# Vector-engine FFN slot: down-projection accumulation factored into a helper and its place in the slot schedule revised

A Trainium2 kernel in raw Bass, reviewed for correctness before it was run.

## The reference

~~~python
import numpy as np
import jax
import jax.numpy as jnp
def _softmax(x, axis=-1):
    return jax.nn.softmax(x, axis=axis)
def _gelu(x):
    return jax.nn.gelu(x, approximate=True)
def _silu(x):
    return jax.nn.silu(x)
def _sigmoid(x):
    return jax.nn.sigmoid(x)
def _layernorm(x, axis=-1, eps=1e-05):
    m = jnp.mean(x, axis=axis, keepdims=True)
    v = jnp.var(x, axis=axis, keepdims=True)
    return (x - m) / jnp.sqrt(v + eps)
def _scatter_add(tgt, idx, src, axis=0):
    return tgt.at[idx].add(src)
def _segment_sum(src, seg, n):
    return jax.ops.segment_sum(src, seg, n)
kernel_name = 'mk_sandwich_d1_jaxref_r4_263028'
def setup_inputs(seed: int=0):
    np.random.seed(seed)
    _w = jnp.asarray
    def _L0_attn_setup():
        import jax, jax.numpy as jnp
        import numpy as np
        B, S, DM = (2, 512, 512)
        H, KVH, HD = (16, 4, 128)
        REP = H // KVH
        ROPE_BASE = 10000.0
        EPS = 1e-06
        def _rope_tables(seq_len, dim):
            inv_freq = 1.0 / ROPE_BASE ** (jnp.arange(0, dim, 2, dtype=jnp.float32) / dim)
            t = jnp.arange(seq_len, dtype=jnp.float32)
            freqs = jnp.outer(t, inv_freq)
            emb = jnp.concatenate([freqs, freqs], -1)
            return (jnp.cos(emb), jnp.sin(emb))
        def _rotate_half(x):
            d = x.shape[-1] // 2
            return jnp.concatenate([-x[..., d:], x[..., :d]], axis=-1)
        key = jax.random.key(seed)
        k0, k1, k2, k3, k4 = jax.random.split(key, 5)
        w = lambda k, o, i: jax.random.normal(k, (o, i), jnp.float32) * (1.0 / np.sqrt(i))
        return {'x': jax.random.normal(k0, (B, S, DM), jnp.float32), 'Wq': w(k1, H * HD, DM), 'Wk': w(k2, KVH * HD, DM), 'Wv': w(k3, KVH * HD, DM), 'Wo': w(k4, DM, H * HD)}
    _L0_attn_in = _L0_attn_setup()
    def _L0_ffn_setup():
        import jax, jax.numpy as jnp
        import numpy as np
        def _sparsify_2to4(h):
            B, S, I = h.shape
            g = h.reshape(B, S, I // 4, 4)
            a = jnp.abs(g)
            _, idx = jax.lax.top_k(a, 2)
            pos = jnp.arange(4)
            mask = (pos == idx[..., 0:1]) | (pos == idx[..., 1:2])
            return (g * mask.astype(g.dtype)).reshape(B, S, I)
        key = jax.random.key(seed)
        k1, k2, k3, k4 = jax.random.split(key, 4)
        B, S, H, I = (4, 512, 512, 2048)
        x = jax.random.normal(k1, (B, S, H), dtype=jnp.float32)
        w_gate = jax.random.normal(k2, (H, I), dtype=jnp.float32) / np.sqrt(H)
        w_up = jax.random.normal(k3, (H, I), dtype=jnp.float32) / np.sqrt(H)
        w_down = jax.random.normal(k4, (I, H), dtype=jnp.float32) / np.sqrt(I)
        return {'x': x, 'w_gate': w_gate, 'w_up': w_up, 'w_down': w_down}
    _L0_ffn_in = _L0_ffn_setup()
    _d = {'L0_attn_x': _L0_attn_in['x'], 'L0_attn_Wq': _L0_attn_in['Wq'], 'L0_attn_Wk': _L0_attn_in['Wk'], 'L0_attn_Wv': _L0_attn_in['Wv'], 'L0_attn_Wo': _L0_attn_in['Wo'], 'L0_ffn_w_gate': _L0_ffn_in['w_gate'], 'L0_ffn_w_up': _L0_ffn_in['w_up'], 'L0_ffn_w_down': _L0_ffn_in['w_down']}
    _x0 = _d['L0_attn_x']
    _d['L0_attn_x'] = jax.random.normal(jax.random.fold_in(jax.random.key(seed), 1), (2, 1024, 512), dtype=_x0.dtype)
    del _x0
    return _d
def reference(L0_attn_x, L0_attn_Wq, L0_attn_Wk, L0_attn_Wv, L0_attn_Wo, L0_ffn_w_gate, L0_ffn_w_up, L0_ffn_w_down):
    def _L0_attn_ref(x, Wq, Wk, Wv, Wo):
        import jax, jax.numpy as jnp
        import numpy as np
        B, S, DM = (2, 512, 512)
        H, KVH, HD = (16, 4, 128)
        REP = H // KVH
        ROPE_BASE = 10000.0
        EPS = 1e-06
        def _rope_tables(seq_len, dim):
            inv_freq = 1.0 / ROPE_BASE ** (jnp.arange(0, dim, 2, dtype=jnp.float32) / dim)
            t = jnp.arange(seq_len, dtype=jnp.float32)
            freqs = jnp.outer(t, inv_freq)
            emb = jnp.concatenate([freqs, freqs], -1)
            return (jnp.cos(emb), jnp.sin(emb))
        def _rotate_half(x):
            d = x.shape[-1] // 2
            return jnp.concatenate([-x[..., d:], x[..., :d]], axis=-1)
        bsz, seq_len, _ = x.shape
        q = (x @ Wq.T).reshape(bsz, seq_len, H, HD).transpose(0, 2, 1, 3)
        k = (x @ Wk.T).reshape(bsz, seq_len, KVH, HD).transpose(0, 2, 1, 3)
        v = (x @ Wv.T).reshape(bsz, seq_len, KVH, HD).transpose(0, 2, 1, 3)
        cos, sin = _rope_tables(seq_len, HD)
        cos, sin = (cos[None, None], sin[None, None])
        q = q * cos + _rotate_half(q) * sin
        k = k * cos + _rotate_half(k) * sin
        k = jnp.repeat(k, REP, axis=1)
        v = jnp.repeat(v, REP, axis=1)
        qf = jax.nn.elu(q) + 1.0
        kf = jax.nn.elu(k) + 1.0
        qf_t = qf.transpose(2, 0, 1, 3)
        kf_t = kf.transpose(2, 0, 1, 3)
        v_t = v.transpose(2, 0, 1, 3)
        def step(carry, inp):
            state, z = carry
            q_s, k_s, v_s = inp
            state = state + k_s[..., :, None] * v_s[..., None, :]
            z = z + k_s
            num = jnp.einsum('bhe,bhed->bhd', q_s, state)
            den = jnp.einsum('bhe,bhe->bh', q_s, z)[..., None] + EPS
            return ((state, z), num / den)
        init = (jnp.zeros((bsz, H, HD, HD), x.dtype), jnp.zeros((bsz, H, HD), x.dtype))
        _, out = jax.lax.scan(step, init, (qf_t, kf_t, v_t))
        out = out.transpose(1, 0, 2, 3).reshape(bsz, seq_len, H * HD)
        return out @ Wo.T
    def _L0_ffn_ref(x, w_gate, w_up, w_down):
        import jax, jax.numpy as jnp
        import numpy as np
        def _sparsify_2to4(h):
            B, S, I = h.shape
            g = h.reshape(B, S, I // 4, 4)
            a = jnp.abs(g)
            _, idx = jax.lax.top_k(a, 2)
            pos = jnp.arange(4)
            mask = (pos == idx[..., 0:1]) | (pos == idx[..., 1:2])
            return (g * mask.astype(g.dtype)).reshape(B, S, I)
        h = jax.nn.silu(jnp.einsum('bsh,hi->bsi', x, w_gate)) * jnp.einsum('bsh,hi->bsi', x, w_up)
        h_sparse = _sparsify_2to4(h)
        return jnp.einsum('bsi,ih->bsh', h_sparse, w_down)
    x = L0_attn_x
    x = x + _layernorm(_L0_attn_ref(_layernorm(x, axis=-1), L0_attn_Wq, L0_attn_Wk, L0_attn_Wv, L0_attn_Wo), axis=-1)
    x = x + _layernorm(_L0_ffn_ref(_layernorm(x, axis=-1), L0_ffn_w_gate, L0_ffn_w_up, L0_ffn_w_down), axis=-1)
    return x
_drawn_inputs = setup_inputs
def setup_inputs(seed=0):
    import zlib
    import numpy as np
    out = dict(_drawn_inputs(seed))
    spreads = {}
    factors = {}
    for name, (base, spread) in spreads.items():
        noise = np.random.default_rng([zlib.crc32(name.encode()), seed]).standard_normal(out[name].shape)
        drawn = base * np.exp(spread * noise) if base else spread * noise
        out[name] = jnp.asarray(drawn.astype(out[name].dtype))
    for name, factor in factors.items():
        out[name] = (out[name] * factor).astype(out[name].dtype)
    return out
~~~

## The kernel before

This version passed the check below.

Parts that the change does not touch are left out, as marked.

~~~python
from contextlib import ExitStack
import numpy as np
import concourse.bass as bass
from concourse import mybir
ALU = mybir.AluOpType
ACT = mybir.ActivationFunctionType
F32 = mybir.dt.float32
F32R = mybir.dt.float32r
BF16 = mybir.dt.bfloat16
P = 128
B, S, DM = 2, 1024, 512
KVH, REP = 4, 4
W = 512
KT = DM // P
TT = S // P
HALF = P // 2
NU = 4
SPU = 8
EPS_LN = 1e-5
EPS_DEN = 1e-6
VP = P + 2
RING_A, RING_F = 5, 4
A_PRO, A_UNIT = 6, 10
F_PRO, F_UNIT = 8, 12
T_SLOT = NU * SPU
T_ITEM = 5 * 2 * NU
T_KV = 2 * 2 * NU
T_STEP = 2 * NU
T_STATE = 7 * NU
W_DVE = {0: 1, 1: 2, 4: 3}
W_POOL = {2: 1, 3: 2, 5: 3, 6: 4, 7: 5, 8: 6, 9: 7}
T_WPOOL_A = A_PRO + len(W_POOL) * (NU - 1) + 2
T_WDVE = len(W_DVE) * (NU - 1) + 2
T_WACT_A = A_PRO + 10 * (NU - 1) + 4
T_W_F = F_PRO + F_UNIT * (NU - 1) + 4
KINDS = ("in", "mid", "out")
def jobs(b, layer, n):
    if n is None:
        return []
    found = []
    if layer == 0:
        if b < B and n in (-5, -4):
            found += [("in", b, 4 + 2 * (n + 5)), ("in", b, 5 + 2 * (n + 5))]
        if b > 0 and n == -5:
            found.append(("out", b - 1, TT - 1))
        if b < B and 27 <= n <= 31:
            found.append(("mid", b, n - 27))
# ... lines 48 to 56 left out
    return found
def jobs_before(b, layer, n):
    if n is None:
        return []
    if layer == 0 and n == -5:
# ... lines 62 to 64 left out
    else:
        found = jobs(b, layer, n - 1)
    return [job for job in found if job[0] != "out"]
def turned(kind, b, t):
    return b * 2 * TT + (TT if kind == "mid" else 0) + t
def item_of(m):
    return m + 5 + max(0, (m + 1) // 4 + (1 if m >= -1 else 0))
def key_item_of(m):
    return item_of(m) + 1
def build(nc, x, wq, wk, wv, wo, wg, wu, wd, cos_t, sin_t, causal, eye, out):
    with ExitStack() as ctx:
        def sb(name, shape, dtype=F32):
            return ctx.enter_context(nc.sbuf_tensor(name, shape, dtype))
        def sem(name):
            return ctx.enter_context(nc.semaphore(name))
        Xh = sb("x_hi", [P, KT, S], F32R)
        Xl = sb("x_lo", [P, KT, S], F32R)
        Y = sb("y_acc", [P, TT, DM])
# ... lines 83 to 118 left out
        YF = scr[:, 0:8, :]
# ... lines 120 to 125 left out
        def xt_in(b, t):
            if b == 0 or t >= 4:
                return scr[:, 4 + t, :]
            return stage[:, 4, :] if t == 2 else xr[:, t % 2, :]
        xn_mid = [scr[:, 0, :], scr[:, 1, :]]
        bank = [ctx.enter_context(nc.psum_tensor(f"bank{i}", [P, W], F32)) for i in range(8)]
        psS, psQ, psK, psO, psD, psY, psSt, psT = bank
        psG, psU, psYF = bank[0:2], [bank[3], bank[2]], bank[4:6]
        def psX(kind, t):
            return ([psK, psT] if kind == "mid" and t < 4 else bank[6:8])[t % 2]
# ... lines 136 to 145 left out
        pool_wf = sem("pool_wf")
        ld_in = [sem(f"ld_in{t}") for t in range(TT)]
        ld_mid = [sem(f"ld_mid{i}") for i in range(2)]
        st_out = sem("st_out")
# ... lines 150 to 195 left out
        pe_u = sem("pe_u")
        pe_d = sem("pe_d")
        act_sg = sem("act_sg")
        act_ab = sem("act_ab")
# ... lines 200 to 203 left out
        dve_hl = sem("dve_hl")
        yf_ok = sem("yf_ok")
        pool_hl = sem("pool_hl")
        block = ctx.enter_context(nc.Block())
        def need(eng, s, b, total, U, per_unit, k):
            if isinstance(U, int):
                k, U = k + U * per_unit, None
                if k <= 0:
                    return
# ... lines 213 to 216 left out
        def first_a_pieces(b, layer, n):
            if n is None or (layer == 0 and n >= 0):
                return []
            if b == 0:
# ... lines 221 to 224 left out
        def first_f(layer, n):
            if layer == 0:
                return [n - 28] if n is not None and n >= 28 else []
            return [6, 7] if n == 0 else []
        w_of_piece_f = [0, 4, 1, 5, 2, 6, 3, 7]
        def q_tile(s, n):
            return {-4: psS, -3: psO, -2: psD}.get(n, psQ)
        def walk_a(eng, b, slot):
            for s in range(-5, 2):
                slot(b, 0, s, s)
            with eng.Fori(0, NU - 1) as U:
                for s in range(2, 2 + SPU):
                    slot(b, U, s, None)
            for s in range(2, 2 + SPU):
                slot(b, NU - 1, s, SPU * (NU - 1) + s)
        def walk_f(eng, b, slot):
            for s in range(0, 5):
                slot(b, 0, s, s)
            with eng.Fori(0, NU - 1) as U:
                for s in range(5, 5 + SPU):
                    slot(b, U, s, None)
            for s in range(5, 5 + SPU):
                slot(b, NU - 1, s, SPU * (NU - 1) + s)
        def exists(n, low, high):
            return n is None or low <= n <= high
        @block.sync
        def _(sp):
            def x_in(b, t):
                if b > 0:
# ... lines 254 to 259 left out
                    else:
                        sp.wait_ge(dve_res, b * TT)
                sp.dma_start(xt_in(b, t), x[b, t * P:(t + 1) * P, :]).then_inc(ld_in[t], 16)
            def x_mid(b, t):
                if t >= 2:
                    sp.wait_ge(dve_res, b * TT + t - 1)
                elif b > 0:
                    sp.wait_ge(pe_xt, turned("in", b, TT))
                sp.dma_start(xr[:, t % 2, :], x[b, t * P:(t + 1) * P, :]).then_inc(ld_mid[t % 2], 16)
            def tables(b):
# ... lines 270 to 273 left out
            def piece_a(b, U, i, src):
                before = i - RING_A
                r, u = before - A_PRO, U
                if i >= A_PRO and r < 0 and not (isinstance(U, int) and U == 0):
                    r, u = r + A_UNIT, U - 1
                if i < A_PRO or r < 0:
                    if before >= 0:
                        sp.wait_ge(pool_w, b * T_WPOOL_A + before + 1)
# ... lines 282 to 288 left out
            def unit_a(b, U, last):
                for j in range(4):
                    piece_a(b, U, A_PRO + j, wo[U, j])
                if not last:
                    for i, src in enumerate([wq[U + 1, 0], wq[U + 1, 1], wq[U + 1, 2], wq[U + 1, 3],
                                             wk[U + 1], wv[U + 1]]):
# ... lines 295 to 301 left out
            def unit_f(b, U, last):
                for j in range(4):
                    piece_f(b, U, F_PRO + j, wd[U, j])
                if not last:
                    for j in range(4):
                        piece_f(b, U, F_PRO + 4 + 2 * j, wg[U + 1, j])
                        piece_f(b, U, F_PRO + 5 + 2 * j, wu[U + 1, j])
            def store(b, t):
                sp.wait_ge(pool_out, b * TT + t + 1)
                sp.dma_start(out[b, t * P:(t + 1) * P, :], Y[:, t, :]).then_inc(st_out, 16)
            first_a = [wq[0, 0], wq[0, 1], wq[0, 2], wq[0, 3], wk[0], wv[0]]
# ... lines 313 to 324 left out
            for b in range(B):
# ... lines 326 to 347 left out
                if b + 1 == B:
                    unit_f(b, NU - 1, True)
                    for t in range(TT):
                        store(b, t)
                else:
# ... lines 353 to 362 left out
                    store(b, 1)
                    for t in range(4, TT):
                        x_in(b + 1, t)
                    tables(b + 1)
                    for t in range(2, 4):
                        store(b, t)
                    for t in range(4, TT):
                        store(b, t)
            sp.wait_ge(st_out, B * TT * 16)
        @block.tensor
        def _(pe):
# ... lines 374 to 398 left out
            def queries(b, U, s, n):
                j = (s + 1) % 4
                if n is not None and n < -1:
                    pe.wait_ge(pool_w, b * T_WPOOL_A + j + 1)
                elif s == 3:
                    need(pe, dve_w, b, T_WDVE, U, 3, W_DVE[4])
                elif 4 <= s <= 6:
                    need(pe, pool_w, b, T_WPOOL_A, U, 7, A_PRO + W_POOL[s + 1])
                if n is None or n >= 0:
                    need(pe, dve_t1, b, T_ITEM, U, 10, item_of(s - 1) + 1)
                elif n == -1:
# ... lines 410 to 415 left out
                elif n == -2 and b > 0:
                    pe.wait_ge(yf_ok, b * (T_SLOT + 2) - 1)
                project(q_tile(s, n), j, ((s + 1) // 4 + 1) % 2).then_inc(pe_q, 1)
            def keys(b, U, s, n):
                if n is not None and n < 0:
                    pe.wait_ge(pool_w, b * T_WPOOL_A + 5)
                elif s == 6:
# ... lines 423 to 434 left out
            def slot_a(b, U, s, n):
                if exists(n, 29, 31) and n is not None:
                    scores(b, U, s, n)
                if exists(n, 1, 32):
# ... lines 439 to 451 left out
                    ins = pe.matmul(psD[:, :], ones[:, :], Sl[m % 2], start=False, stop=first, skip_group_check=True)
                    if not first:
                        need(pe, dve_stl, b, T_STATE, U, 7, 7 * mu + ms)
                        three(o3, Sth[:, 0, :], Stl[:, 0, :], big_h[:, par, :, t], big_l[:, par, :, t], False, True)
# ... lines 456 to 475 left out
                if n == -1:
                    pe.wait_ge(dve_xl, turned("in", b, TT))
                if n == 32:
                    pe.wait_ge(dve_xl, turned("mid", b, 4))
# ... lines 480 to 482 left out
                if exists(n, 0, 28):
                    scores(b, U, s, n)
                if n is not None and n >= 0:
                    for kind, jb, t in jobs_before(b, 0, n):
                        turn(kind, jb, t)
                if exists(n, 2, 33):
# ... lines 489 to 511 left out
                if s % 4 == 3 and exists(n, -1, 27):
                    if n is not None and n < 0:
                        pe.wait_ge(pool_w, b * T_WPOOL_A + 6)
                    elif s == 7:
                        need(pe, pool_w, b, T_WPOOL_A, U, 7, A_PRO + W_POOL[9])
                    need(pe, dve_t1, b, T_ITEM, U, 10, key_item_of(s - 1) + 1)
                    project(psK, 5, ((s + 1) // 4) % 2).then_inc(pe_kv, 1)
                if n is not None and n < 0:
                    for kind, jb, t in jobs_before(b, 0, n):
                        turn(kind, jb, t)
            def slot_f(b, U, s, n):
# ... lines 523 to 528 left out
                if n == 4:
                    pe.wait_ge(dve_xl, turned("mid", b, TT))
                if n == 5:
                    pe.wait_ge(y_ok, (b + 1) * (T_SLOT + 1))
                if exists(n, 0, 31):
                    if n is not None and n < 4:
                        pe.wait_ge(pool_wf, b * T_W_F + 2 * j + 2)
                    elif s >= 8 and s < 12:
# ... lines 537 to 541 left out
                    project(psU[s % 2], 4 + j, (s // 4) % 2).then_inc(pe_u, 1)
                for kind, jb, t in jobs_before(b, 1, n):
                    turn(kind, jb, t)
                if exists(n, 5, 36):
                    y = s - 5
                    d, ts = y // 4, y % 4
                    need(pe, yf_ok, b, T_SLOT + 2, U, SPU, y + 1)
                    for i in range(4):
                        if ts == 0 and i < 2:
# ... lines 551 to 553 left out
                        if s == 5:
                            need(pe, pool_wf, b, T_W_F, U, F_UNIT, F_PRO + i + 1)
                        ins = three(psYF[y % 2][:, :], big_h[:, d % 2, i, ts * P:(ts + 1) * P],
                                    big_l[:, d % 2, i, ts * P:(ts + 1) * P], Oh[:, i, :], Ol[:, i, :],
                                    i == 0, i == 3)
                    ins.then_inc(pe_d, 1)
                if n == 32 and b + 1 < B:
                    for q in (-5, -4, -3):
# ... lines 562 to 570 left out
        def _(act):
            copy = nc.scalar.copy
            def split_x(kind, b, t):
                ps = psX(kind, t)
                act.wait_ge(pe_xt, turned(kind, b, t) + 1)
# ... lines 576 to 598 left out
            def slot_a(b, U, s, n):
# ... lines 600 to 608 left out
                if n == -4 and b > 0:
                    act.wait_ge(pool_out, b * TT)
                if q_item:
                    need(act, pe_q, b, T_SLOT, U, SPU, m + 6)
                    need(act, dve_x, b, T_ITEM, U, 10, it)
                    turn_half(q_tile(m, n - 1 if n is not None else None))(rot).then_inc(act_rot, 1)
                if k_item:
                    need(act, pe_kv, b, T_KV, U, 4, 2 * ((s + 1) // 4) + 1)
                    need(act, pe_tr, b, T_KV, U, 4, 2 * ((s + 1) // 4))
                    turn_half(psK)(vT).then_inc(act_rot, 1)
                if n is not None and 29 <= n <= 31:
                    split_scores(b, U, s)
                if exists(n, 1, 32) and ms < SPU - 1:
# ... lines 622 to 640 left out
                if exists(n, 0, 28):
                    split_scores(b, U, s)
                for job in jobs_before(b, 0, n):
                    split_x(*job)
                if q_item:
                    need(act, dve_f, b, T_ITEM, U, 10, it + 1)
                    if m >= 3 or n is None:
                        need(act, pe_pv, b, T_SLOT, U, SPU, s)
                    copy(big_h[:, ((m + 1) // 4 + 1) % 2, (m + 1) % 4, :], fq).then_inc(act_fh, 1)
# ... lines 650 to 693 left out
            def slot_f(b, U, s, n):
# ... lines 695 to 714 left out
                if exists(n, 0, 31):
                    need(act, pe_g, b, T_SLOT, U, SPU, s + 1)
                    need(act, dve_h, b, T_SLOT, U, SPU, s)
                    nc.scalar.activation(sg, psG[s % 2][:, :], ACT.Silu).then_inc(act_sg, 1)
                for job in jobs_before(b, 1, n):
                    split_x(*job)
                if j == 0 and exists(n, 4, 32):
                    d = s // 4 - 1
# ... lines 723 to 727 left out
            for t in range(4):
                split_x("in", 0, t)
            for b in range(B):
                walk_a(act, b, slot_a)
                walk_f(act, b, slot_f)
        @block.vector
        def _(dve):
            def source(kind, b, t):
                return {"in": xt_in(b, t), "mid": Y[:, t, :], "out": YF[:, t, :]}[kind]
            def count(kind, b, t, second=False):
                return (b * TT + t) * (2 if kind == "mid" else 1) + second
            def variances(todo, second=False):
                for kind, b, t in todo:
                    if kind == "in":
                        dve.wait_ge(ld_in[t], (b + 1) * 16)
                    elif kind == "out":
                        dve.wait_ge(yf_ok, b * (T_SLOT + 2) + 2 + 24 + t + 1)
                    elif second:
                        dve.wait_ge(dve_res, b * TT + t + 1)
                    else:
                        dve.wait_ge(y_ok, b * (T_SLOT + 1) + 1 + 24 + t + 1)
                    dve.bn_stats(stat[kind][:, t % 2, :], source(kind, b, t)).then_inc(dve_stat[kind], 1)
                for kind, b, t in todo:
                    dve.wait_ge(dve_stat[kind], count(kind, b, t, second) + 1)
                    dve.bn_aggr(mv[kind][:, t % 2, :], stat[kind][:, t % 2, :]).then_inc(dve_var[kind], 1)
            def normalise(kind, b, t, dst, second=False):
# ... lines 754 to 756 left out
                return dve.tensor_scalar(dst, source(kind, b, t), mv[kind][:, t % 2, 0:1],
                                         rstd[kind][:, t % 2:t % 2 + 1], ALU.subtract, ALU.mult)
            def middle(todo):
                todo = [job for job in todo if job[0] != "in"]
                for kind, b, t in todo:
                    normalise(kind, b, t, source(kind, b, t)).then_inc(dve_norm[kind], 1)
                for kind, b, t in todo:
                    if kind == "mid":
                        dve.wait_ge(dve_norm[kind], b * TT + t + 1)
                        dve.wait_ge(ld_mid[t % 2], (b * TT + t) // 2 * 16 + 16)
                        dve.tensor_tensor(Y[:, t, :], Y[:, t, :], xr[:, t % 2, :], ALU.add).then_inc(dve_res, 1)
                variances([job for job in todo if job[0] == "mid"], second=True)
            def late(todo):
                for kind, b, t in todo:
                    if kind != "out":
                        xn = xt_in(b, t) if kind == "in" else xn_mid[t % 2]
                        normalise(kind, b, t, xn, second=kind == "mid").then_inc(dve_xn, 1)
            def split_x(kind, b, t):
                ps = psX(kind, t)
                dve.wait_ge(act_xh, turned(kind, b, t) + 1)
# ... lines 777 to 785 left out
                need(dve, pe_s, b, T_SLOT, U, SPU, s + 1)
                need(dve, pool_sl, b, T_SLOT, U, SPU, s)
                dve.tensor_tensor(Sf.rearrange("p (h t) -> p h t", h=4),
                                  psS[:, :].rearrange("p (h t) -> p h t", h=4),
                                  mask[:, :].rearrange("p (o t) -> p o t", o=1).to_broadcast([P, 4, P]),
                                  ALU.mult).then_inc(dve_sf, 1)
            def slot_a(b, U, s, n):
                m = s - 1
                it = item_of(m)
                mu, ms = m // SPU, m % SPU
                q_item = exists(n, -4, 27)
                k_item = m % 4 == 2 and exists(n, -1, 27)
                pstep = ((m + 1) // 4 + 1) % 2
                if n is not None and 29 <= n <= 31:
                    mask_scores(b, U, s, n)
                todo = jobs(b, 0, n)
                variances(todo)
                if n == -4:
                    dve.wait_ge(tab_ld, b * 32 + 32)
                if q_item:
                    need(dve, act_rot, b, T_ITEM, U, 10, it + 1)
                    dve.tensor_tensor(xq, q_tile(m, n - 1 if n is not None else None)[:, :], cosb[:, pstep, :], ALU.mult).then_inc(dve_t1, 1)
                    dve.tensor_tensor(rot, rot, sinb[:, pstep, :], ALU.mult).then_inc(dve_t2, 1)
                if k_item:
                    kstep = ((s + 1) // 4) % 2
                    need(dve, act_rot, b, T_ITEM, U, 10, it + 2)
                    dve.tensor_tensor(xk, psK[:, :], cosb[:, kstep, :], ALU.mult).then_inc(dve_t1, 1)
                    dve.tensor_tensor(vT, vT, sinb[:, kstep, :], ALU.mult).then_inc(dve_t2, 1)
                if q_item:
                    need(dve, dve_t2, b, T_ITEM, U, 10, it + 1)
                    dve.tensor_tensor(xq, xq, rot, ALU.add).then_inc(dve_x, 1)
                if k_item:
                    need(dve, dve_t2, b, T_ITEM, U, 10, it + 2)
                    dve.tensor_tensor(xk, xk, vT, ALU.add).then_inc(dve_x, 1)
                if exists(n, 0, 28):
                    mask_scores(b, U, s, n)
                if exists(n, 1, 32) and ms < SPU - 1:
                    need(dve, act_sth, b, T_STATE, U, 7, 7 * mu + ms + 1)
                    dve.tensor_tensor(Stl[:, 0, :], psSt[:, 0:P], Sth[:, 0, :].bitcast(F32), ALU.subtract)
                    dve.tensor_tensor(Stl[:, 1, :], psSt[:, P:P + 1].to_broadcast([P, P]),
                                      Sth[:, 1, :].bitcast(F32), ALU.subtract).then_inc(dve_stl, 1)
                if s % 4 == 0 and exists(n, 0, 28):
                    need(dve, act_kvh, b, T_KV, U, 4, 2 * (s // 4) + 1)
                    dve.tensor_tensor(Vl[:, :, :], psT[:, :].rearrange("p (c d) -> p c d", c=4),
                                      Vh[:, :, 0:P].bitcast(F32), ALU.subtract).then_inc(dve_kvl, 1)
                if exists(n, 1, 32):
                    need(dve, act_r0, b, T_SLOT, U, SPU, s)
                    dve.scalar_tensor_tensor(Tn, psD[:, :], EPS_DEN, r0, ALU.add, ALU.mult).then_inc(dve_T, 1)
                if q_item:
                    need(dve, act_exp, b, T_ITEM, U, 10, it + 1)
                    dve.tensor_scalar(Eq, Eq, 1.0, None, ALU.min).then_inc(dve_m, 1)
                if exists(n, 1, 32):
                    need(dve, dve_T, b, T_SLOT, U, SPU, s)
                    dve.scalar_tensor_tensor(Tn, Tn, 2.0, r0, ALU.subtract, ALU.mult).then_inc(dve_U, 1)
                if q_item:
                    need(dve, dve_m, b, T_ITEM, U, 10, it + 1)
                    need(dve, pool_fl, b, T_ITEM, U, 10, it)
                    dve.scalar_tensor_tensor(fq, xq, 0.0, Eq, ALU.max, ALU.add).then_inc(dve_f, 1)
                if k_item:
                    need(dve, act_exp, b, T_ITEM, U, 10, it + 2)
                    dve.tensor_scalar(Ek, Ek, 1.0, None, ALU.min).then_inc(dve_m, 1)
                if exists(n, 1, 32):
                    need(dve, dve_U, b, T_SLOT, U, SPU, s)
                    need(dve, pool_al, b, T_SLOT, U, SPU, m)
                    dve.scalar_tensor_tensor(of, Tn, -1.0, psO[:, :], ALU.mult, ALU.mult).then_inc(dve_a, 1)
                middle(todo)
                if k_item:
                    need(dve, dve_m, b, T_ITEM, U, 10, it + 2)
                    dve.scalar_tensor_tensor(kf, xk, 0.0, Ek, ALU.max, ALU.add).then_inc(dve_f, 1)
                for job in jobs_before(b, 0, n):
                    split_x(*job)
                late(todo)
                if s == 2 and exists(n, 2, 25):
                    wlo_a(b, U, 4, Wl[:, 0, :], Wh[:, 0, :])
                if n == 2:
                    dve.wait_ge(y_ok, b * (T_SLOT + 1) + 1)
                if exists(n, 2, 33):
                    need(dve, pe_y, b, T_SLOT, U, SPU, s - 1)
                    t = (s - 2) % SPU
                    dve.tensor_tensor(Y[:, t, :], psY[:, :], Y[:, t, :], ALU.add).then_inc(y_ok, 1)
                if s == 9 and exists(n, 2, 25):
                    for h in range(2):
                        wlo_a(b, U + 1, h, Ol[:, h, :], Oh[:, h, :])
                if n == 1:
                    for h in range(2):
                        wlo_a(b, 0, h, Ol[:, h, :], Oh[:, h, :])
                if s % 4 == 0 and exists(n, 0, 28):
                    need(dve, act_kvh, b, T_KV, U, 4, 2 * (s // 4) + 2)
                    dve.tensor_tensor(KTl[:, :, :].rearrange("p c d -> p (c d)"), psT[:, :],
                                      KTh[:, :, :].rearrange("p c d -> p (c d)").bitcast(F32), ALU.subtract).then_inc(dve_kvl, 1)
            def slot_f(b, U, s, n):
                if exists(n, 1, 32):
                    i = (s - 1) % 4
                    need(dve, pe_u, b, T_SLOT, U, SPU, s)
                    need(dve, act_sg, b, T_SLOT, U, SPU, s)
                    if s >= 5:
                        d = (s - 1) // 4 - 1
                        if i < 2:
                            need(dve, pool_hl, b, 4 * NU, U, 4, 2 * d + i + 1)
                        else:
                            need(dve, dve_hl, b, 4 * NU, U, 4, 2 * d + i - 1)
                    dve.tensor_tensor(hid[:, i, :], psU[(s - 1) % 2][:, :], sg, ALU.mult).then_inc(dve_h, 1)
                todo = jobs(b, 1, n)
                if n == 32:
                    for job in jobs_before(b, 1, n):
                        split_x(*job)
                variances(todo)
                def pair(i, c, steps):
                    need(dve, act_ab, b, T_SLOT, U, SPU, steps)
                    dve.tensor_tensor(c, ab[:, 2 * i, :], ab[:, 2 * i + 1, :], ALU.is_ge)
                    dve.tensor_tensor(Wmax[i], ab[:, 2 * i, :], ab[:, 2 * i + 1, :], ALU.max)
                    return dve.tensor_tensor(ab[:, 2 * i, :], ab[:, 2 * i, :], ab[:, 2 * i + 1, :], ALU.min)
                if s % 4 == 3 and exists(n, 3, 31):
                    pair(0, c01, s - 1).then_inc(dve_self, 1)
                if s % 4 == 0 and exists(n, 4, 32):
                    d = s // 4 - 1
                    pair(1, c23, s).then_inc(dve_self, 1)
                    k0, per = d * SELF_F, 2 * SELF_F
                    def own(k):
                        need(dve, dve_self, b, SELF, U, per, k0 + k)
                    own(2)
                    dve.tensor_tensor(pw, ab[:, 0, :], Wmax[1], ALU.is_ge).then_inc(dve_self, 1)
                    dve.tensor_tensor(qw, ab[:, 2, :], Wmax[0], ALU.is_gt).then_inc(dve_rank, 1)
                    own(3)
                    need(dve, dve_rank, b, T_STEP, U, 2, d + 1)
                    dve.tensor_tensor(rr, qw, pw, ALU.subtract).then_inc(dve_self, 1)
                    dve.tensor_tensor(pw, pw, qw, ALU.subtract).then_inc(dve_self, 1)
                    own(5)
                    dve.tensor_tensor(m0, c01, rr, ALU.is_gt).then_inc(dve_self, 1)
                    dve.tensor_tensor(m2, c23, pw, ALU.is_gt).then_inc(dve_self, 1)
                    dve.tensor_scalar(rr, rr, -1.0, 1.0, ALU.mult, ALU.add).then_inc(dve_self, 1)
                    dve.tensor_scalar(pw, pw, -1.0, 1.0, ALU.mult, ALU.add).then_inc(dve_self, 1)
                    own(6)
                    dve.tensor_tensor(hid[:, 0, :], hid[:, 0, :], m0, ALU.mult).then_inc(dve_hs, 1)
                    own(8)
                    dve.tensor_tensor(c01, c01, rr, ALU.is_lt).then_inc(dve_self, 1)
                    own(9)
                    dve.tensor_tensor(c23, c23, pw, ALU.is_lt).then_inc(dve_self, 1)
                    own(10)
                    dve.tensor_tensor(hid[:, 1, :], hid[:, 1, :], c01, ALU.mult).then_inc(dve_hs, 1)
                    own(7)
                    dve.tensor_tensor(hid[:, 2, :], hid[:, 2, :], m2, ALU.mult).then_inc(dve_hs, 1)
                    own(11)
                    dve.tensor_tensor(hid[:, 3, :], hid[:, 3, :], c23, ALU.mult).then_inc(dve_hs, 1)
                    for i in range(2, 4):
                        need(dve, act_hh, b, 8 * NU, U, 8, 4 * d + i + 1)
                        dve.tensor_tensor(big_l[:, d % 2, i, :], hid[:, i, :], big_h[:, d % 2, i, :].bitcast(F32),
                                          ALU.subtract).then_inc(dve_hl, 1)
                middle(todo)
                if n != 32:
                    for job in jobs_before(b, 1, n):
                        split_x(*job)
                late(todo)
                if n == 5:
                    dve.wait_ge(yf_ok, b * (T_SLOT + 2) + 2)
                if exists(n, 5, 36):
                    y = s - 5
                    need(dve, pe_d, b, T_SLOT, U, SPU, y + 1)
                    t = y % TT
                    dve.tensor_tensor(YF[:, t, :], psYF[y % 2][:, :], YF[:, t, :], ALU.add).then_inc(yf_ok, 1)
            SELF_F = 11
            SELF = SELF_F * T_STEP
            dve.memset(eps_den[:, :], EPS_DEN)
            dve.memset(mhalf[:, :], -0.5)
            dve.memset(eps_ln[:, :], EPS_LN)
            dve.memset(rot, 1.0).then_inc(dve_const, 1)
            dve.memset(xq, 0.0).then_inc(dve_const, 1)
            dve.wait_ge(dve_const, 2)
            dve.tensor_copy(ones[:, :], rot[:, 0:P])
            dve.tensor_copy(Vh[:, :, P:P + 1], rot[:, 0:4].rearrange("p (c o) -> p c o", o=1))
            dve.tensor_copy(Vh[:, :, P + 1:P + 2], xq[:, 0:4].rearrange("p (c o) -> p c o", o=1)).then_inc(const_ok, 1)
            first = [("in", 0, t) for t in range(4)]
            variances(first[0:2])
            late(first[0:2])
            variances(first[2:4])
            for t in range(4):
                split_x("in", 0, t)
                if t < 2:
                    late(first[t + 2:t + 3])
            for b in range(B):
                walk_a(dve, b, slot_a)
                walk_f(dve, b, slot_f)
            todo = jobs(B, 0, -5)
            variances(todo)
            middle(todo)
        @block.gpsimd
        def _(pool):
            eps_done = []
            def lo(dst, full, hi):
                return pool.tensor_tensor(dst, full, hi.bitcast(F32), ALU.subtract)
            def deviations(todo, second=False):
                for kind, b, t in todo:
                    k = (b * TT + t) * (2 if kind == "mid" else 1) + second
                    r = rstd[kind][:, t % 2:t % 2 + 1]
                    pool.wait_ge(dve_var[kind], k + 1)
                    pool.tensor_tensor(r, mv[kind][:, t % 2, 1:2], eps_ln[:, :], ALU.add).then_inc(pool_eps, 1)
                    eps_done.append(1)
                    pool.wait_ge(pool_eps, len(eps_done))
                    pool.tensor_tensor(r, r, mhalf[:, :], ALU.pow).then_inc(pool_rs[kind], 1)
            def add_out(todo):
                for kind, b, t in todo:
                    if kind == "out":
                        pool.wait_ge(dve_norm[kind], b * TT + t + 1)
                        pool.tensor_tensor(Y[:, t, :], YF[:, t, :], Y[:, t, :], ALU.add).then_inc(pool_out, 1)
            def wlo_a(b, U, i, dst, hi):
                need(pool, act_w, b, T_WACT_A, U, A_UNIT, i + 1)
                lo(dst, stage[:, i % RING_A, :], hi).then_inc(pool_w, 1)
            def wlo_f(b, U, i, dst, hi):
                need(pool, act_wf, b, T_W_F, U, F_UNIT, i + 1)
                lo(dst, stage[:, i % RING_F, :], hi).then_inc(pool_wf, 1)
            def slot_a(b, U, s, n):
                m = s - 1
                it = item_of(m)
                deviations(jobs(b, 0, n))
                for i in first_a_pieces(b, 0, n):
                    wlo_a(b, 0, i, Wl[:, i, :], Wh[:, i, :])
                if n == -1:
                    if b > 0:
                        pool.wait_ge(st_out, b * TT * 16)
                    pool.memset(Y[:, :, :], 0.0).then_inc(y_ok, 1)
                if exists(n, 0, 31):
                    need(pool, act_sh, b, T_SLOT, U, SPU, s + 1)
                    lo(Sl[s % 2], Sf, Sh[s % 2]).then_inc(pool_sl, 1)
                if exists(n, -4, 27):
                    par, h = ((m + 1) // 4 + 1) % 2, (m + 1) % 4
                    need(pool, act_fh, b, T_ITEM, U, 10, it + 1)
                    lo(big_l[:, par, h, :], fq, big_h[:, par, h, :]).then_inc(pool_fl, 1)
                if m % 4 == 2 and exists(n, -1, 27):
                    need(pool, act_fh, b, T_ITEM, U, 10, it + 2)
                    lo(Kl[:, :], kf, Kh[:, :]).then_inc(pool_fl, 1)
                if exists(n, 1, 32):
                    need(pool, act_ah, b, T_SLOT, U, SPU, s)
                    lo(Al[:, :, :].rearrange("p h t -> p (h t)"), of,
                       Ah[:, :, :].rearrange("p h t -> p (h t)")).then_inc(pool_al, 1)
                deviations([job for job in jobs(b, 0, n) if job[0] == "mid"], second=True)
                add_out(jobs(b, 0, n))
                if s == 3 and exists(n, 2, 25):
                    wlo_a(b, U, A_PRO + 5, Wl[:, 1, :], Wh[:, 1, :])
                    wlo_a(b, U, A_PRO + 6, Wl[:, 2, :], Wh[:, 2, :])
                if s == 4 and exists(n, 2, 25):
                    wlo_a(b, U, A_PRO + 7, Wl[:, 3, :], Wh[:, 3, :])
                    wlo_a(b, U, A_PRO + 8, Wl[:, 4, :], Wh[:, 4, :])
                if s == 5 and exists(n, 2, 25):
                    wlo_a(b, U, A_PRO + 9, Wl[:, 5, :], Wh[:, 5, :])
                if s == 9 and exists(n, 2, 25):
                    for h in range(2, 4):
                        wlo_a(b, U + 1, A_PRO + h, Ol[:, h, :], Oh[:, h, :])
                if n == 1:
                    for h in range(2, 4):
                        wlo_a(b, 0, A_PRO + h, Ol[:, h, :], Oh[:, h, :])
                for i in first_f(0, n):
                    wlo_f(b, 0, i, Wl[:, w_of_piece_f[i], :], Wh[:, w_of_piece_f[i], :])
            def slot_f(b, U, s, n):
# ... lines 1039 to 1048 left out
                deviations(jobs(b, 1, n))
                deviations([job for job in jobs(b, 1, n) if job[0] == "mid"], second=True)
                add_out(jobs(b, 1, n))
                for i in first_f(1, n):
                    wlo_f(b, 0, i, Wl[:, w_of_piece_f[i], :], Wh[:, w_of_piece_f[i], :])
                if n == 4:
                    pool.wait_ge(pe_xt, turned("mid", b, TT))
                    pool.memset(YF, 0.0).then_inc(yf_ok, 2)
                if 5 <= s <= 8 and exists(n, 5, 28):
                    i = s - 5
# ... lines 1059 to 1070 left out
_OUT = ((B, S, DM), "float32")
def kernel(L0_attn_x, L0_attn_Wq, L0_attn_Wk, L0_attn_Wv, L0_attn_Wo,
# ... lines 1073 to 1090 left out
    arrays = {
# ... lines 1092 to 1094 left out
        "cos_t": np.concatenate([cos, cos]), "sin_t": np.concatenate([-sin, sin]),
        "causal": (place[:, None] <= place[None, :]).astype(np.float32),
        "eye": np.eye(P, dtype=np.float32),
    }
    nc = bacc.Bacc("TRN2", target_bir_lowering=False, num_devices=1)
    args = [nc.dram_tensor(n, a.shape, mybir.dt.from_np(a.dtype), kind="ExternalInput").ap()
            for n, a in arrays.items()]
    shape, dtype = _OUT
    args.append(nc.dram_tensor("out", shape, mybir.dt.from_np(np.dtype(dtype)), kind="ExternalOutput").ap())
# ... lines 1104 to 1107 left out
~~~

## The change

The accumulation of each down-projection result into `YF` is lifted out of the vector engine's `slot_f` into a helper, `add_down`. In the drain slots, `n >= 33`, the helper runs at the front of the slot, so `psYF` is released and `yf_ok` rises before the layer-norm work of the output tiles begins. In the other slots, the rolled loop included, it stays at the end. The aim is to shorten the tail of the FFN phase without changing the arithmetic.

~~~diff
--- before.py
+++ after.py
@@ -872,8 +872,16 @@
                 if s % 4 == 0 and exists(n, 0, 28):
                     need(dve, act_kvh, b, T_KV, U, 4, 2 * (s // 4) + 2)
                     dve.tensor_tensor(KTl[:, :, :].rearrange("p c d -> p (c d)"), psT[:, :],
                                       KTh[:, :, :].rearrange("p c d -> p (c d)").bitcast(F32), ALU.subtract).then_inc(dve_kvl, 1)
+            def add_down(b, U, s, n):
+                if n == 5:
+                    dve.wait_ge(yf_ok, b * (T_SLOT + 2) + 2)
+                if exists(n, 5, 36):
+                    y = s - 5
+                    need(dve, pe_d, b, T_SLOT, U, SPU, y + 1)
+                    t = y % TT
+                    dve.tensor_tensor(YF[:, t, :], psYF[y % 2][:, :], YF[:, t, :], ALU.add).then_inc(yf_ok, 1)
             def slot_f(b, U, s, n):
                 if exists(n, 1, 32):
                     i = (s - 1) % 4
                     need(dve, pe_u, b, T_SLOT, U, SPU, s)
@@ -885,8 +893,10 @@
                         else:
                             need(dve, dve_hl, b, 4 * NU, U, 4, 2 * d + i - 1)
                     dve.tensor_tensor(hid[:, i, :], psU[(s - 1) % 2][:, :], sg, ALU.mult).then_inc(dve_h, 1)
                 todo = jobs(b, 1, n)
+                if n is not None and n >= 33:
+                    add_down(b, U, s, n)
                 if n == 32:
                     for job in jobs_before(b, 1, n):
                         split_x(*job)
                 variances(todo)
@@ -930,20 +940,10 @@
                     for i in range(2, 4):
                         need(dve, act_hh, b, 8 * NU, U, 8, 4 * d + i + 1)
                         dve.tensor_tensor(big_l[:, d % 2, i, :], hid[:, i, :], big_h[:, d % 2, i, :].bitcast(F32),
                                           ALU.subtract).then_inc(dve_hl, 1)
-                middle(todo)
-                if n != 32:
-                    for job in jobs_before(b, 1, n):
-                        split_x(*job)
-                late(todo)
-                if n == 5:
-                    dve.wait_ge(yf_ok, b * (T_SLOT + 2) + 2)
-                if exists(n, 5, 36):
-                    y = s - 5
-                    need(dve, pe_d, b, T_SLOT, U, SPU, y + 1)
-                    t = y % TT
-                    dve.tensor_tensor(YF[:, t, :], psYF[y % 2][:, :], YF[:, t, :], ALU.add).then_inc(yf_ok, 1)
+                if n is None or n <= 32:
+                    add_down(b, U, s, n)
             SELF_F = 11
             SELF = SELF_F * T_STEP
             dve.memset(eps_den[:, :], EPS_DEN)
             dve.memset(mhalf[:, :], -0.5)
~~~

## The check

The check is the build for the chip, then a run in the instruction-level simulator with its race detector on. The run must end, and the outputs must be finite and agree with the reference within bounds. The ways it can end:

A. it passes
B. a data race: two accesses to the same memory (SBUF, PSUM or DRAM) that nothing orders, a PSUM bank conflict among them
C. a semaphore race: a wait that different increments can meet, or an increment or clear that is not ordered with a wait and can change what the wait sees
D. deadlock or hang: instructions wait on each other for ever, whether the build finds the cycle, the simulator stops, or the run times out
E. NaN or inf turns up in an output or on the way
F. wrong values: finite, but they differ from the reference by more than the check allows
G. a read of memory that was never written or still holds another tile's data, or an access out of bounds
H. the build refuses the kernel: no space, an operand or instruction that the hardware rules do not allow, or a check of the builder such as low-precision accumulation
I. the chip stops the program with an error

## The review, before the run

**What the diff does to `slot_f`.** The last hunk removes more than the accumulation block. It also deletes `middle(todo)`, the `if n != 32:` loop over `split_x(*job)`, and `late(todo)`. No hunk puts them back. The old `slot_f` is shown whole and held each of these once, and the line offsets of the hunks leave no room for a hidden copy. After the change, the vector engine's FFN slots compute `todo`, run `variances(todo)`, and split only at `n == 32`.

**Which jobs depend on the deleted calls.** The visible part of `jobs` gives layer 0 the tiles `("mid", b, n - 27)` for `27 <= n <= 31`, which is tiles 0 to 4. The rest of `jobs` is not shown. The tensor engine's `if n == 4: pe.wait_ge(dve_xl, turned("mid", b, TT))` in `slot_f` needs all eight, so mid tiles 5 to 7 belong to FFN slots before 4. The output tiles other than the last, and the next batch's first input tiles, must also be FFN jobs.

**Counts for b = 0.**
- Each mid tile makes two statistics passes. One comes from `variances(todo)`, the other from `variances(..., second=True)` inside `middle`. After tiles 0 to 4, `dve_stat["mid"]` and `dve_var["mid"]` are both 10.
- The first pass of tile 5 takes both to 11.
- The pool engine's first `deviations` for tile 5 waits for 11 and passes. Its second, `deviations([... "mid"], second=True)`, has `k = 5*2 + 1 = 11` and waits for `dve_var["mid"] >= 12`. Only the missing `middle` would supply that increment.
- For tile 6, `bn_stats` takes `dve_stat["mid"]` to 12. The next wait is `count("mid", 0, 6) + 1 = 13`. Only the vector engine increments that semaphore, so it waits on itself. Two tiles in one slot give the same stall.
- `late` gives no `dve_xn` for tile 5, so the tensor engine's `turn` should never get its input. `pe_xt` then does not advance for the scalar engine's `split_x`. The tensor engine's `dve_xl >= 16` at `n == 4` cannot be reached either, because tiles 5 to 7 are never split by the vector engine.
- The output path is cut too. `add_out` waits for `dve_norm["out"]`, which comes only from `middle`, and the store waits for `pool_out`.

**Could something fire earlier?** Everything before FFN slot 0 is unchanged.
- Slot 0 only writes `stat["mid"]` and `mv["mid"]` for tile 5. Their parity slot was last used by tile 3, whose `late` normalise in the attention phase has already consumed it.
- `bn_stats` of tile 6 touches `stat`, which only the vector engine reads. Its `bn_aggr`, which would overwrite `mv`, is never issued.
- An output-tile race on `mv["out"]` or `rstd["out"]`, now that `normalise` no longer orders them, would need much later slots that are not reached.
- No wrong increment can satisfy the pool's wait for 12, because the vector engine stops first.

**The moved accumulation, checked safe.**
- `add_down` runs once per `n` from 5 to 36. The two guards, `n >= 33` and `n is None or n <= 32`, are disjoint and cover the loop body.
- The `yf_ok` total stays at 2 + 32 per batch.
- Waiting for `pe_d` at the front of slots 33 to 36 closes no cycle. The tensor engine's work there depends on earlier vector slots.
- The `n == 5` wait for the pool's memset remains with the helper.
- Shapes, dtypes and operands are unchanged. The builder has no new instruction form to refuse.

**Least trusted place.** The end of the vector engine's `slot_f`, where the layer-norm and split steps used to stand. The hidden remainder of `jobs` decides in which slot the stall begins, but every reading of it needs `middle` and `late` in the FFN phase.

Chances: A 1%, B 2%, C 1%, D 93%, E 0.5%, F 1%, G 0.5%, H 0.5%, I 0.5%.

Forecast: D

## The result

The version deadlocked.

~~~text
DeadlockException: Deadlock detected!
simulate(): machine quiescent with 20 timeline(s) still parked — deadlock:
  core 0 I-1798: parked on SemWait { wait: SyncWait { sync_type: semaphore, id: 141, ant_name: Some("dve_xn"), wait_mode: sem_ge_imm, wait_value: Some(14), wait_reg: None }, receive_overhead_ns: 12 }
  core 0 I-219: parked on SemWait { wait: SyncWait { sync_type: semaphore, id: 145, ant_name: Some("dve_res"), wait_mode: sem_ge_imm, wait_value: Some(6), wait_reg: None }, receive_overhead_ns: 0 }
  core 0 I-4943: parked on SemWait { wait: SyncWait { sync_type: semaphore, id: 142, ant_name: Some("pe_xt"), wait_mode: sem_ge_imm, wait_value: Some(14), wait_reg: None }, receive_overhead_ns: 8 }
  core 0 I-4945: parked on DeviceAcquire { device: Engine { engine: Activation, component: WAIT_STAGE }, role: OTHER, parts: DeviceParts { mask: 65535, mode: 0 } }
  core 0 I-4947: parked on DeviceAcquire { device: Engine { engine: Activation, component: WAIT_STAGE }, role: OTHER, parts: DeviceParts { mask: 65535, mode: 0 } }
  core 0 I-6706: parked on SemWait { wait: SyncWait { sync_type: semaphore, id: 130, ant_name: Some("dve_stat_mid"), wait_mode: sem_ge_imm, wait_value: Some(13), wait_reg: None }, receive_overhead_ns: 7 }
  core 0 I-6708: parked on DeviceAcquire { device: Engine { engine: DVE, component: WAIT_STAGE }, role: OTHER, parts: DeviceParts { mask: 65535, mode: 0 } }
  core 0 I-8411: parked on SemWait { wait: SyncWait { sync_type: semaphore, id: 133, ant_name: Some("dve_var_mid"), wait_mode: sem_ge_imm, wait_value: Some(12), wait_reg: None }, receive_overhead_ns: 35 }
  core 0 I-8413: parked on DeviceAcquire { device: Engine { engine: Pool, component: WAIT_STAGE }, role: OTHER, parts: DeviceParts { mask: 65535, mode: 0 } }
  core 0 I-8415: parked on DeviceAcquire { device: Engine { engine: Pool, component: WAIT_STAGE }, role: OTHER, parts: DeviceParts { mask: 65535, mode: 0 } }
  core 0 I-8417: parked on DeviceAcquire { device: Engine { engine: Pool, component: WAIT_STAGE }, role: OTHER, parts: DeviceParts { mask: 65535, mode: 0 } }
  core 0 I-8419: parked on DeviceAcquire { device: Engine { engine: Pool, component: WAIT_STAGE }, role: OTHER, parts: DeviceParts { mask: 65535, mode: 0 } }
  core 0 I-8421: parked on DeviceAcquire { device: Engine { engine: Pool, component: WAIT_STAGE }, role: OTHER, parts: DeviceParts { mask: 65535, mode: 0 } }
  core 0 I-8423: parked on DeviceAcquire { device: Engine { engine: Pool, component: WAIT_STAGE }, role: OTHER, parts: DeviceParts { mask: 65535, mode: 0 } }
[cut]
~~~

## The repair

A later version passed the same check. Against the failing version:

~~~diff
--- before.py
+++ after.py
@@ -935,18 +935,23 @@
                     dve.tensor_tensor(hid[:, 1, :], hid[:, 1, :], c01, ALU.mult).then_inc(dve_hs, 1)
                     own(7)
                     dve.tensor_tensor(hid[:, 2, :], hid[:, 2, :], m2, ALU.mult).then_inc(dve_hs, 1)
                     own(11)
                     dve.tensor_tensor(hid[:, 3, :], hid[:, 3, :], c23, ALU.mult).then_inc(dve_hs, 1)
                     for i in range(2, 4):
                         need(dve, act_hh, b, 8 * NU, U, 8, 4 * d + i + 1)
                         dve.tensor_tensor(big_l[:, d % 2, i, :], hid[:, i, :], big_h[:, d % 2, i, :].bitcast(F32),
                                           ALU.subtract).then_inc(dve_hl, 1)
+                middle(todo)
+                if n != 32:
+                    for job in jobs_before(b, 1, n):
+                        split_x(*job)
+                late(todo)
                 if n is None or n <= 32:
                     add_down(b, U, s, n)
             SELF_F = 11
             SELF = SELF_F * T_STEP
             dve.memset(eps_den[:, :], EPS_DEN)
             dve.memset(mhalf[:, :], -0.5)
             dve.memset(eps_ln[:, :], EPS_LN)
             dve.memset(rot, 1.0).then_inc(dve_const, 1)
             dve.memset(xq, 0.0).then_inc(dve_const, 1)
~~~

## Why

**The fault.** The last hunk of the change replaces the end of the vector engine's `slot_f`. Along with the accumulation into `YF`, it deletes `middle(todo)`, the `if n != 32:` loop over `split_x(*job)`, and `late(todo)`. Only the accumulation comes back, as `add_down`. The FFN slots still start each layer-norm job with `variances(todo)` but no longer normalise it, and they split only at `n == 32`.

**The arithmetic, batch 0.** Each mid tile is meant to raise `dve_stat["mid"]` and `dve_var["mid"]` twice: once from `variances(todo)`, and once from `variances(..., second=True)` inside `middle`. Tiles 0 to 4 run in the attention phase at `27 <= n <= 31`, where `slot_a` still calls `middle` and `late`. They leave both semaphores at 10, `dve_res` at 5 and `dve_xn` at 8 + 5 = 13.

Tile 5's first pass, in an FFN slot, takes both statistics semaphores to 11. Its second pass no longer exists. The `bn_stats` of tile 6 then takes `dve_stat["mid"]` to 12. Its `bn_aggr` needs `count("mid", 0, 6) + 1` = 13.

**The parked waits match.**
- Vector: `dve_stat_mid` 13 is tile 6's first `bn_aggr`. Only the vector engine raises this semaphore. In code order the missing increment belonged to tile 5's `middle`, before tile 6's `variances`. Nothing later on that engine can run to supply it.
- Pool: `dve_var_mid` 12 is `k + 1` with `k = 5*2 + 1`, the second pass for tile 5.
- Sync: `dve_res` 6 is `b * TT + t - 1` with `t = 7`. The load of mid tile 7 waits for tile 5's residual add, which sits in `middle`.
- Scalar: `pe_xt` 14 is `turned("mid", 0, 5) + 1`, the split of tile 5.
- `dve_xn` 14 is the same number. It fits the tensor engine's turn of tile 5, although the body of `turn` is not printed. Only `late` raises `dve_xn`.

The shown `DeviceAcquire` entries want an engine's wait stage, which fits instructions queued behind these waits. This is not a cycle between engines: four wait, directly or through one another, on vector work that was deleted, and the vector engine waits on a count that its own deleted code would have raised before the wait.

**The repair.** It puts the three deleted pieces back before `add_down` and changes nothing else.
- `middle(todo)` restores the normalise, the residual add that raises `dve_res`, and the second statistics pass. `dve_stat["mid"]` then reaches 12 before tile 6 and 13 with tile 6's own `bn_stats`, and the pool engine gets its 12.
- `late(todo)` raises `dve_xn` to 14, so tile 5 can be turned and `pe_xt` can follow.
- The `split_x` loop restores the vector half of the hi/lo split, which the tensor engine's wait on `dve_xl` at `n == 4` expects.

`middle` is also where `dve_norm["out"]` rises, which `add_out` and then the stores need. So the repair cures the fault: it restores work the result depends on, and that version agreed with the reference.

The helper and its early call at `n >= 33` are in both the failing and the repaired version. They have nothing to do with the deadlock, and the repaired run shows that this placement is sound under the check.

**Not settled.** The printed lines do not give the FFN slots of tiles 5 to 7. No run restores the three pieces one at a time; by the code they supply different semaphores, though the increment in the vector engine's `split_x` is not printed. The parked list is cut, and no timing is shown, so whether the early accumulation shortens the tail is open.

## On a chip

It would hang there too (not run): by the code, the waits for `dve_stat["mid"]` 13 and `dve_var["mid"]` 12 have no increment left that could meet them. The Trainium skill's "Debugging Trainium Hangs" lists unsatisfiable semaphore waits as a usual cause of kernel-level hangs, and an execute that outlives its limit ends in a timeout.

## The review in hindsight

The review was right. The deciding step was to read the last hunk for everything it removed: "The last hunk removes more than the accumulation block." It then counted two statistics passes per mid tile and reached the two numbers the tool printed, 13 on the vector engine and 12 on the pool engine, with tiles 6 and 5 named correctly.

One remark is loose: "Two tiles in one slot give the same stall." That holds for tiles 5 and 6 together. For tiles 6 and 7 together, `bn_stats` would run twice, the count would reach 13, and tile 6's `bn_aggr` would run and raise `dve_var["mid"]` to 12. The claim that no wrong increment could satisfy the pool's wait would then fail too.

The case cannot arise, and the code shows it. With two mid tiles in one `todo`, the passing version would itself stall, since the second tile's `bn_aggr` waits for a count two above the first's while only one more `bn_stats` has run. So each mid tile has its own slot, which the review could have stated instead.

## What to carry to other kernels

When a change moves a block into a helper, list every statement in the deleted lines and find each one again in the added lines. For each missing call, list the semaphores it raises and compare the running count with the next wait, including waits on the same engine. A job spread over several calls, such as statistics, normalise and split, can stall on its next job if only the first call survives.
